# A change to a kernel

A Trainium2 kernel in raw Bass. Each change is traced through the code before it is run; then its result is given, and at the end why.

## The inputs

From the reference program:

~~~python
kernel_name = 'mk_recurrent_d1_jaxref_r8_aba9d5'
~~~

The reference program's inputs, by name, type and shape:

~~~text
L0_attn_x: float32 [4, 512, 128]
L0_attn_Wq: float32 [128, 128]
L0_attn_bq: float32 [128]
L0_attn_Wl: float32 [128, 32]
L0_attn_bl: float32 [32]
L0_attn_Wk: float32 [32, 128]
L0_attn_bk: float32 [128]
L0_attn_Wv: float32 [32, 128]
L0_attn_bv: float32 [128]
L0_attn_Wo: float32 [128, 128]
L0_attn_bo: float32 [128]
L0_ffn_Wqkv: float32 [6, 128, 3072]
L0_ffn_q_scale: float32 [6, 64]
L0_ffn_k_scale: float32 [6, 64]
L0_ffn_Wo: float32 [6, 1024, 128]
L0_ffn_ln_g: float32 [6, 128]
L0_ffn_ln_b: float32 [6, 128]
L0_ffn_W1: float32 [6, 128, 682]
L0_ffn_b1: float32 [6, 682]
L0_ffn_W2: float32 [6, 341, 128]
L0_ffn_b2: float32 [6, 128]
~~~

## The kernel

This version passes the check below. Parts that the changes do not touch are left out, as marked.

~~~python
import concourse.bass as bass
from concourse import mybir
from contextlib import ExitStack
import numpy as np
B, S, D = 4, 512, 128
T = B * S
NT = T // 128
H = 16
DH = D // H
LAT = D // 4
DEPTH = 6
HD = 64
INNER = H * HD
PAIRS = INNER // 128
W = 32
NW = S // W
HID = int(D * 4 * 2 / 3)
HT = HID // 128
TAIL = HID - HT * 128
HN = HT + 1
NU = B * HN
NPAR = 5 + 2 * HN
NEG = -1e30
def gated_stack_kernel(nc, x, wq0, wl0, wk0, wv0, vec0, wog0, qkv, wo, par, w1, w2,
                       rot, mask, const, out):
    f32, bf16 = mybir.dt.float32, mybir.dt.bfloat16
    ALU, ACT, AX = mybir.AluOpType, mybir.ActivationFunctionType, mybir.AxisListType
    ds = bass.ds
    ctx = ExitStack()
    with ctx:
        def sb(name, shape, dt=f32):
            return ctx.enter_context(nc.sbuf_tensor(name, shape, dt))
        def sem(name):
            return ctx.enter_context(nc.semaphore(name))
        xT = sb("xT", [128, T])
        xs = sb("xs", [128, B, S])
        rot_sb = sb("rot_sb", [128, 4, S])
        mask_sb = sb("mask_sb", [128, 1024], bf16)
        const_sb = sb("const_sb", [128, 608])
# ... lines 40 to 47 left out
        wo_sb = sb("wo_sb", [128, 128])
        par_all = sb("par_all", [128, DEPTH * NPAR])
        par_sb = sb("par_sb", [128, NPAR])
        w1_sb = sb("w1_sb", [128, 2 * HID])
        w2_sb = sb("w2_sb", [128, HN, 128])
        big = sb("big", [128, 18 * T])
        def region(n, k=1):
            return big[:, n * T:(n + k) * T]
        qE, kE, uq, uk, xsw, qr, kr, sqq, sqk, P0, P1, oT = (region(n) for n in range(12))
        V = [region(12).rearrange("p (w c) -> p w c", c=128), region(13).rearrange("p (w c) -> p w c", c=128)]
        xsw = xsw.rearrange("p (w c) -> p w c", c=128)
        P = (P0, P1)
        Pv = [t.rearrange("p (h w c) -> p h w c", h=2, c=64) for t in P]
        PD = region(14, 4).rearrange("p (h w s b l) -> p h w s b l", h=2, s=2, b=B, l=W)
        rq_row = sb("rq_row", [128, 2, NW + 1, W])
# ... lines 63 to 66 left out
        SKEW = NW + 2
# ... lines 68 to 85 left out
        PT = [region(n, 2).rearrange("p (c k t) -> p c k t", c=4, k=2) for n in (8, 10, 12)]
# ... lines 87 to 108 left out
        s_dram = nc.dram_tensor("scored_out", [128, T], f32, kind="Internal").ap()
        scratch = nc.dram_tensor("piece_scratch", [2, 3, 128, 512], bf16, kind="Internal").ap()
        X = ctx.enter_context(nc.psum_tensor("X", [128, 2048], f32))
        Y = ctx.enter_context(nc.psum_tensor("Y", [128, 2048], f32))
        def pairs(t, h):
            a = t[:, h]
            return bass.AP(a.tensor, a.offset, [list(a.ap[0]), [W, NW], [1, 2 * W]])
        def bank(t, n, k=1):
            return t[:, 512 * n:512 * (n + k)]
        ld_x, ld_c, ld_w0 = [sem(f"ld_x{q}") for q in range(4)], sem("ld_c"), sem("ld_w0")
        init_v, init_p = sem("init_v"), sem("init_p")
        i_var, i_rstd, i_xn, i_tr, i_xT = (sem(n) for n in ("i_var", "i_rstd", "i_xn", "i_tr", "i_xT"))
        dv = sem("dv")
        a_q, a_lat, a_latA, a_k, a_vmm, a_pc, a_v, a_qf, a_kf = (
            sem(n) for n in ("a_q", "a_lat", "a_latA", "a_k", "a_vmm", "a_pc", "a_v", "a_qf", "a_kf"))
        a_scr, a_st, a_s, a_mx, a_mp, a_mt, a_mr, a_mrow = (
            sem(n) for n in ("a_scr", "a_st", "a_s", "a_mx", "a_mp", "a_mt", "a_mr", "a_mrow"))
        a_rT = sem("a_rT")
        a_sT, a_exp, a_pv, a_raw, a_den, a_rec, a_on, a_acc, a_out = (
            sem(n) for n in ("a_sT", "a_exp", "a_pv", "a_raw", "a_den", "a_rec", "a_on", "a_acc", "a_out"))
        ld_qkv, ld_wo, ld_rot, rot_ok = sem("ld_qkv"), sem("ld_wo"), sem("ld_rot"), sem("rot_ok")
        s_saved, ld_end, pd_zero, pd_ok, sq_ok, xs_zero = (sem(n) for n in ("s_saved", "ld_end", "pd_zero", "pd_ok", "sq_ok", "xs_zero"))
        xs_ok, xsw_ok, par_ok = sem("xs_ok"), sem("xsw_ok"), sem("par_ok")
        p_mm, p_ev = sem("p_mm"), sem("p_ev")
        v_mm, v_ev = sem("v_mm"), sem("v_ev")
        ss_mm, ss_tr, rn_ok, rq_ok, m_ok = (sem(n) for n in ("ss_mm", "ss_tr", "rn_ok", "rq_ok", "m_ok"))
        u_ok, c_ok, sh_ok, r_ok = (sem(n) for n in ("u_ok", "c_ok", "sh_ok", "r_ok"))
        s_mm, s_rd, s_sub, e_ok, d_ok, pn_ok = (sem(n) for n in ("s_mm", "s_rd", "s_sub", "e_ok", "d_ok", "pn_ok"))
        o_mm, o_ev, y_mm, y_add = (sem(n) for n in ("o_mm", "o_ev", "y_mm", "y_add"))
        ld_w = sem("ld_w")
        c_mm, c_ev, var_mm, var_ev, rs_ok, rb_mm, t_ok, xn_ok = (
            sem(n) for n in ("c_mm", "c_ev", "var_mm", "var_ev", "rs_ok", "rb_mm", "t_ok", "xn_ok"))
        h_mm, g_ok, h_ok, z_mm, z_add = (sem(n) for n in ("h_mm", "g_ok", "h_ok", "z_mm", "z_add"))
        f_g, f_p, f_tr, f_o, st = (sem(n) for n in ("f_g", "f_p", "f_tr", "f_o", "st"))
        rs, vr = sem("rs"), sem("vr")
        sm, lo, po = sem("sm"), sem("lo"), sem("po")
        passed = sem("passed")
        block = ctx.enter_context(nc.Block())
        BESIDE = 20
        AHEAD = 32 - BESIDE
        top_slots = (bank(X, 0, 2), bank(X, 2, 2), bank(Y, 0, 2))
        def stand(eng):
            eng.sem_inc(passed, 1)
        @block.sync
        def _(sp):
            xv = x.rearrange("(n p) d -> p n d", p=128)
            for q in range(4):
                sp.dma_start(x_in[:, 4 * q:4 * q + 4, :], xv[:, 4 * q:4 * q + 4, :]).then_inc(ld_x[q], 16)
            sp.dma_start(const_sb[:], const).then_inc(ld_c, 16)
            for dst, src in ((wq0_sb, wq0), (wl0_sb, wl0), (wk0_sb, wk0), (wv0_sb, wv0), (vec0_sb, vec0)):
                sp.dma_start(dst[:], src).then_inc(ld_w0, 16)
            sp.dma_start(wog_sb[:], wog0.rearrange("p (g m) -> p g m", g=4)).then_inc(ld_w0, 16)
            sp.dma_start(mask_f, mask).then_inc(ld_c, 16)
            sp.dma_start(par_all[:], par).then_inc(ld_c, 16)
            sp.dma_start(slab[:], qkv[0]).then_inc(ld_qkv, 16)
            sp.dma_start(wo_sb[:], wo[0]).then_inc(ld_wo, 16)
            sp.dma_start(w1_sb[:], w1[0]).then_inc(ld_w, 16)
            sp.dma_start(w2_sb[:, 0:HT, :], w2[0, 0:HT * 128].rearrange("(j p) n -> p j n", p=128)).then_inc(ld_w, 16)
            sp.dma_start(w2_sb[0:TAIL, HT, :], w2[0, HT * 128:HID]).then_inc(ld_w, 16)
            sp.wait_ge(init_p, 9)
            def stacks(b, par):
                for t in range(2):
                    sp.wait_ge(a_pc, 2 * b + 1 + t)
                    sp.dma_start(scratch[t].rearrange("c p t -> p c t"), pieces[:, t]).then_inc(a_scr, 16)
                sp.wait_ge(a_scr, 32 * b + 32)
                stand(sp)
                sp.wait_ge(a_sT, 32 * b + 32)
                for c in range(3):
                    for p in range(3):
                        sp.dma_start(qst[par][24 * p + 8 * c:24 * p + 8 * c + 8, :, :],
                                     scratch[0, p].rearrange("(r h) t -> r h t", h=H)).then_inc(a_st, 16)
                for c in range(3):
                    sp.dma_start(kst[par][24 * c:24 * c + 24, :, :],
                                 scratch[1].rearrange("c (r h) t -> (c r) h t", h=H)).then_inc(a_st, 16)
                sp.wait_ge(a_mr, b + 1)
                for p in range(3):
                    sp.dma_start(qst[par][96 + p:97 + p, :, :], mrows[16 * p:16 * p + 16, :]).then_inc(a_mrow, 16)
            with sp.Fori(0, B // 2) as j:
                for k in range(2):
                    stacks(2 * j + k, k)
            sp.dma_start(rot_sb[:], rot.rearrange("p (a t) -> p a t", a=4)).then_inc(ld_rot, 16)
            sp.wait_ge(a_out, B + 1)
            sp.dma_start(s_dram, s_new).then_inc(s_saved, 16)
            def next_qkv(it):
                sp.wait_ge(v_mm, 4 * it + 4)
                stand(sp)
                sp.dma_start(slab[:], qkv[it + 1]).then_inc(ld_qkv, 16)
            def next_wo(it):
                sp.wait_ge(y_mm, 4 * it + 4)
                stand(sp)
                sp.dma_start(wo_sb[:], wo[it + 1]).then_inc(ld_wo, 16)
            with sp.Fori(0, DEPTH - 1) as L:
                next_qkv(L * PAIRS)
                next_qkv(L * PAIRS + 1)
                with sp.Fori(0, PAIRS - 2) as hp:
                    next_qkv(L * PAIRS + hp + 2)
                    next_wo(L * PAIRS + hp)
                sp.wait_ge(r_ok, 2 * PAIRS * L + 2 * PAIRS)
                stand(sp)
                sp.dma_start(rot_sb[:], rot.rearrange("p (a t) -> p a t", a=4)).then_inc(ld_rot, 16)
                next_wo(L * PAIRS + PAIRS - 2)
                next_wo(L * PAIRS + PAIRS - 1)
                sp.wait_ge(z_mm, 4 * L + 4)
                stand(sp)
                sp.dma_start(w1_sb[:], w1[L + 1]).then_inc(ld_w, 16)
                sp.dma_start(w2_sb[:, 0:HT, :],
                             w2[L + 1, 0:HT * 128].rearrange("(j p) n -> p j n", p=128)).then_inc(ld_w, 16)
                sp.dma_start(w2_sb[0:TAIL, HT, :], w2[L + 1, HT * 128:HID]).then_inc(ld_w, 16)
            next_qkv((DEPTH - 1) * PAIRS)
            next_qkv((DEPTH - 1) * PAIRS + 1)
            with sp.Fori(0, PAIRS - 3) as hp:
                next_qkv((DEPTH - 1) * PAIRS + hp + 2)
                next_wo((DEPTH - 1) * PAIRS + hp)
            next_wo((DEPTH - 1) * PAIRS + PAIRS - 3)
            next_wo((DEPTH - 1) * PAIRS + PAIRS - 2)
            sp.wait_ge(y_mm, 4 * DEPTH * PAIRS)
            sp.wait_ge(s_saved, 16)
            sp.dma_start(sT, s_dram).then_inc(ld_end, 16)
# ... lines 227 to 233 left out
        def _(pe):
            def mm(o, l, r, start=True, stop=True, **k):
                return pe.matmul(o, l, r, start=start, stop=stop, **k)
            pe.wait_ge(ld_c, 48)
            pe.wait_ge(init_v, 7)
            for n in range(NT):
                pe.wait_ge(i_xn, n + 1)
                pe.transpose(Y[:, n * 128:n * 128 + 128], x_n[:, n, :], ident).then_inc(i_tr, 1)
            pe.wait_ge(ld_w0, 96)
            pe.wait_ge(i_xT, 4)
            pe.sem_inc(a_sT, 64)
            pe.sem_inc(s_mm, 2)
            pe.sem_inc(o_mm, 1)
            def l0_qk(b):
                xb = xT[:, ds(b * S, S)]
                mm(bank(Y, 0), wq0_sb[:], xb).then_inc(a_q, 1)
                mm(bank(Y, 1)[0:LAT], wl0_sb[:], xb).then_inc(a_lat, 1)
                pe.wait_ge(a_latA, b + 1)
                pe.wait_ge(a_qf, b + 1)
                mm(bank(Y, 0), wk0_sb[:], latA[0:LAT, :]).then_inc(a_k, 1)
            def l0_v(b):
                for k in range(4):
                    i = mm(bank(Y, 2)[:, 128 * k:128 * k + 128], latA[0:LAT + 1, 128 * k:128 * k + 128], wv0_sb[:])
                i.then_inc(a_vmm, 1)
            def l0_top(b, par, n):
                h, q = n // 4, n % 4
                if n == 0:
                    pe.wait_ge(a_kf, b + 1)
                    pe.wait_ge(a_st, 192 * b + 192)
                if n >= 2:
                    pe.wait_ge(a_mx, 64 * b + n - 1)
                mm(bank(Y, n % 2), qst[par][0:72, h, 128 * q:128 * q + 128], kst[par][0:72, h, :]).then_inc(a_s, 1)
            def l0_top2(b, par, m, first):
                if m == 0:
                    pe.wait_ge(a_kf, b + 1)
                    pe.wait_ge(a_st, 192 * b + 192)
                if m >= 3:
                    pe.wait_ge(a_mx, 64 * b + 2 * m - 4)
                for n in (2 * m, 2 * m + 1):
                    h, q = n // 4, n % 4
                    mm(top_slots[(m - first) % 3][:, 512 * (n % 2):512 * (n % 2) + 512],
                       qst[par][0:72, h, 128 * q:128 * q + 128], kst[par][0:72, h, :]).then_inc(a_s, 1)
            def l0_rows(b):
                pe.wait_ge(a_mp, b + 1)
                stand(pe)
                for q in range(4):
                    i = pe.transpose(bank(Y, 0).bitcast(bf16)[0:48, 128 * q:128 * q + 128],
                                     mpc[:, q].rearrange("p c h -> p (c h)"), identb[:])
                i.then_inc(a_mt, 1)
                pe.wait_ge(a_mr, b + 1)
# ... lines 284 to 297 left out
            def l0_unit(b, par, lot, c):
                if lot == 0 and c == 0:
                    pe.wait_ge(a_mrow, 48 * b + 48)
                h, n = 4 * (lot // 2) + c, 4 * lot + c
                if n >= 2:
                    pe.wait_ge(a_exp, 32 * b + n - 1)
                for k in range(2):
                    t = 2 * (lot % 2) + k
                    i = mm(bank(X, 2 * (n % 2) + k), kst[par][0:99, h, 128 * t:128 * t + 128], qst[par][0:99, h, :])
                i.then_inc(a_sT, 1)
                if c % 2 and lot:
                    l0_pv(b, lot - 1, c // 2)
            def l0_out(b, g):
                pe.wait_ge(a_on, 4 * b + g + 1)
                if g == 0:
                    pe.wait_ge(a_out, b + 1)
                i = mm(bank(Y, 3), wog_sb[:, g, :], onorm[:, g, :], start=g == 0, stop=g == 3)
                if g == 3:
                    i.then_inc(a_acc, 1)
# ... lines 317 to 346 left out
            YB = (1, 2, 3, 0)
            def project(it, t, ns=range(4)):
                if t == 0:
                    pe.wait_ge(ld_qkv, 16 * it + 16)
                for n in ns:
                    b = YB[n]
                    if t == 0:
                        pe.wait_ge(y_add, 4 * it + n + 1)
                    else:
                        pe.wait_ge(p_ev, 8 * it + n + 1)
                    mm(bank(Y, b), slab[:, t, :], xs[:, b, :]).then_inc(p_mm, 1)
            def project_v(it):
                for w in range(NW):
                    if w % 4 == 0:
                        pe.wait_ge(p_ev, 8 * it + 5 + (3, 0, 1, 2)[w // 4])
                    i = mm(Y[:, 128 * w:128 * w + 128], xsw[:, w, :], slab[:, 2, :])
                    if w % 4 == 3:
                        i.then_inc(v_mm, 1)
            def norms(it):
                pe.wait_ge(v_ev, 4 * it + 1)
                pe.wait_ge(sq_ok, 2 * it + 2)
                for t in range(2):
                    for b in range(B):
                        i = mm(bank(Y, 0)[32 * b:32 * b + 32], headsum[:, t, :], (sqq, sqk)[t][:, S * b:S * b + S],
                               start=t == 0, stop=t == 1)
                i.then_inc(ss_mm, 1)
            BESIDE_S = {(0, 7): (0, 3)}
            def scores(it, beside=False):
                pe.wait_ge(o_ev, 4 * it + 4)
                for n in range(4):
                    mm(bank(X, n), identb[:], mask_sb[:, 512 * (n % 2):512 * (n % 2) + 512])
                pe.wait_ge(r_ok, 2 * it + 2)
                stand(pe)
                for h in range(2):
                    for w in range(NW):
# ... lines 382 to 406 left out
            def out_project(it, next_in_banks):
                pe.wait_ge(ld_wo, 16 * it + 16)
                for n, b in enumerate(YB):
                    pe.wait_ge(o_ev, 4 * it + n + 9)
                    pe.wait_ge(y_add, 4 * it + n + 9)
                    if next_in_banks:
                        pe.wait_ge(v_ev, 4 * it + 9 + b)
                        if b == 0:
                            pe.wait_ge(ss_tr, it + 3)
                    mm(bank(Y, b), wo_sb[:], oT[:, S * n:S * n + S]).then_inc(y_mm, 1)
# ... lines 417 to 423 left out
                def start(it):
                    pe.wait_ge(ss_tr, it + 1)
                    pe.wait_ge(v_ev, 4 * it + 4)
                def step(it, par):
                    pe.wait_ge(s_rd, 2 * it)
                    start(it)
                    project(it + 1, 0, range(3))
                    scores(it, True)
                    project(it + 1, 1, range(0, 4))
                    outputs(it - 1, 1 - par, it)
                    project_v(it + 1)
                    norms(it + 1)
                    out_project(it - 1, True)
# ... lines 437 to 467 left out
                def down(b):
                    if b >= 2:
                        pe.wait_ge(z_add, 4 * L + b + 3)
                    for j in range(HN):
                        pe.wait_ge(h_ok, NU * L + HN * b + j + 1)
                        k = 128 if j < HT else TAIL
                        i = mm(bank(Y, 2 + b % 2), w2_sb[0:k, j, :], hid[0:k, b % 2, j, :], start=j == 0, stop=j == HT)
                    i.then_inc(z_mm, 1)
# ... lines 476 to 494 left out
        def _(act):
            def copy(o, i):
                return act.activation(o, i, ACT.Copy)
# ... lines 498 to 504 left out
            def l0_latent(b):
                act.wait_ge(a_lat, b + 1)
                act.activation(latA[0:LAT, :], bank(Y, 1)[0:LAT], ACT.Identity,
                               bias=vec0_sb[0:LAT, 3:4]).then_inc(a_latA, 1)
            def l0_exps(b):
                for lot in range(8):
                    if lot >= 3:
                        act.wait_ge(a_pv, 8 * b + lot - 2)
                    for c in range(4):
                        n = 4 * lot + c
                        act.wait_ge(a_sT, 32 * b + n + 65)
                        act.activation(PT[lot % 3][:, c], bank(X, 2 * (n % 2), 2).rearrange("p (k t) -> p k t", k=2),
                                       ACT.Exp).then_inc(a_exp, 1)
                act.wait_ge(a_acc, b + 1)
                act.activation(s_new[:, ds(b * S, S)], bank(Y, 3), ACT.Identity, bias=vec0_sb[:, 2:3]).then_inc(a_out, 1)
            l0_latent(0)
            with act.Fori(0, B - 1) as b:
# ... lines 522 to 524 left out
            def project(it, t, ns=range(4), first=False):
                if not first and ns[0] == 0:
                    act.wait_ge(u_ok, 2 * it + t - 1)
                    act.wait_ge(c_ok, 2 * it + t - 1)
                for n in ns:
                    b = (1, 2, 3, 0)[n]
                    act.wait_ge(p_mm, 8 * it + 4 * t + n + 1)
                    copy((qE, kE)[t][:, S * b:S * b + S], bank(Y, b)).then_inc(p_ev, 1)
            def squares(it):
                for t in range(2):
                    act.wait_ge(p_ev, 8 * it + 4 * t + 4)
                    act.activation((sqq, sqk)[t], (qE, kE)[t], ACT.Square).then_inc(sq_ok, 1)
            def diagonal(it, par, bs):
                act.wait_ge(pn_ok, 2 * it + 2)
                act.wait_ge(o_mm, 4 * it + 1)
                for b in bs:
                    r = slice(32 * b, 32 * b + 32)
                    copy(PD[r, :, :, :, b, :].rearrange("p h w s l -> p (h w s) l"),
                         P[par][r].rearrange("p (n l) -> p n l", l=W)).then_inc(pd_ok, 1)
            def project_v(it, par):
                for c in range(4):
                    act.wait_ge(v_mm, 4 * it + c + 1)
                    copy(V[par][:, 4 * c:4 * c + 4, :], bank(Y, c).rearrange("p (w c) -> p w c", c=128)).then_inc(v_ev, 1)
            def exps(it, par, h):
                act.wait_ge(s_sub, 2 * it + h + 1)
                Ph = P[par][:, 1024 * h:1024 * h + 1024]
                act.activation(Ph, Ph, ACT.Exp).then_inc(e_ok, 1)
            def outputs(it):
                for n in range(4):
                    act.wait_ge(o_mm, 4 * it + n + 2)
                    copy(oT[:, S * n:S * n + S], bank(X, n)).then_inc(o_ev, 1)
            def first_step(it):
                project(it + 1, 0)
                project(it + 1, 1)
                squares(it + 1)
                exps(it, 0, 0)
                project_v(it + 1, 1)
                exps(it, 0, 1)
                diagonal(it, 0, (0, 1))
            def step(it, par):
                project(it + 1, 0)
                diagonal(it - 1, 1 - par, (2, 3))
                project(it + 1, 1, (0,))
                exps(it, par, 0)
                project(it + 1, 1, (1, 2, 3))
                exps(it, par, 1)
                squares(it + 1)
                outputs(it - 1)
                project_v(it + 1, 1 - par)
                diagonal(it, par, (0, 1))
            with act.Fori(0, DEPTH) as L:
                act.wait_ge(z_add, 4 * L + 4)
                copy(xs[0:64, :, :], xT[0:64].rearrange("p (b t) -> p b t", b=B)).then_inc(xs_ok, 1)
                act.wait_ge(par_ok, L + 1)
                project(L * PAIRS, 0, first=True)
                project(L * PAIRS, 1, first=True)
                squares(L * PAIRS)
# ... lines 582 to 595 left out
                for b in range(B):
                    act.wait_ge(c_mm, 4 * L + b + 1)
                    act.activation(xsq[:, S * b:S * b + S], bank(Y, b), ACT.Square)
                    act.activation(xc[:, S * b:S * b + S], bank(Y, b), ACT.Identity,
                                   scale=par_sb[:, 2:3]).then_inc(c_ev, 1)
                for b in range(B):
                    act.wait_ge(t_ok, 4 * L + b + 1)
                    act.activation(xn[:, S * b:S * b + S], xn[:, S * b:S * b + S], ACT.Identity,
                                   bias=par_sb[:, 3:4]).then_inc(xn_ok, 1)
                slots = (bank(X, 0, 2), bank(X, 2, 2), bank(Y, 0, 2))
                for n in range(NU):
# ... lines 607 to 611 left out
                    act.activation(gel[0:m, n % 4, :], slots[n % 3][0:m, 512:1024], ACT.Gelu,
                                   bias=par_sb[0:m, 5 + HN + j:6 + HN + j]).then_inc(g_ok, 1)
            for b in range(B):
                if b == 0:
                    act.wait_ge(z_add, 4 * DEPTH + 4)
                act.activation(gate[:, S * b:S * b + S], xT[:, S * b:S * b + S], ACT.Silu).then_inc(f_g, 1)
        @block.vector
        def _(v):
            steps = [0]
            def link(ins, s, base):
                steps[0] += 1
                ins.then_inc(s, 1)
                v.wait_ge(s, base + steps[0])
            def bcast(a, n):
                return a.unsqueeze(2).broadcast_to([128, a.shape[1], n])
            def inverse_root(r, a, t, s, base):
                i32 = mybir.dt.int32
                link(v.tensor_scalar(r.bitcast(i32), a.bitcast(i32), -0.5, float(0x5F3759DF), ALU.mult, ALU.add), s, base)
                for _ in range(4):
                    link(v.tensor_tensor(t, r, r, ALU.mult), s, base)
                    link(v.scalar_tensor_tensor(t, t, -0.5, a, ALU.mult, ALU.mult), s, base)
                    link(v.scalar_tensor_tensor(r, t, 1.5, r, ALU.add, ALU.mult), s, base)
            v.sem_inc(y_add, 12)
            v.sem_inc(z_add, 4)
            v.wait_ge(ld_c, 48)
            v.tensor_copy(identb[:], ident).then_inc(init_v, 1)
            v.tensor_copy(mask_sb[:], mask_f).then_inc(init_v, 1)
            v.memset(red[:], NEG).then_inc(init_v, 1)
# ... lines 640 to 651 left out
            steps[0] = 0
            link(v.tensor_scalar(var0[:], mv[:, :, 1], 1e-5, None, ALU.add), dv, NT)
            inverse_root(rstd0[:], var0[:], var0t[:], dv, NT)
            for n in range(NT):
                v.tensor_scalar(x_n[:, n, :], x_in[:, n, :], mv[:, n, 0:1], rstd0[:, n:n + 1],
                                ALU.subtract, ALU.mult).then_inc(i_xn, 1)
            v.wait_ge(ld_w0, 96)
            def split(t, src, base):
                for c in range(3):
                    link(v.tensor_copy(pieces[:, t, c, :], src), lo, base)
                    if c < 2:
                        link(v.tensor_tensor(src, src, pieces[:, t, c, :], ALU.subtract), lo, base)
            def l0_qk(b):
                steps[0], base = 0, 17 * b
                v.wait_ge(a_q, b + 1)
                link(v.tensor_scalar(qf, bank(Y, 0), vec0_sb[:, 0:1], float(DH) ** -0.5, ALU.add, ALU.mult), lo, base)
                v.sem_inc(a_qf, 1)
                split(0, qf, base)
                v.sem_inc(a_pc, 1)
                v.wait_ge(a_k, b + 1)
                link(v.tensor_scalar(kf, bank(Y, 0), vec0_sb[:, 1:2], None, ALU.add), lo, base)
                v.sem_inc(a_kf, 1)
                split(1, kf, base)
                v.sem_inc(a_pc, 1)
            def l0_v(b):
                v.wait_ge(a_vmm, b + 1)
                v.tensor_copy(V32[:, :, :, 0:DH], bank(Y, 2).rearrange("p (k h c) -> p k h c", k=4, c=DH)).then_inc(a_v, 1)
            def l0_top(b, ns):
                for n in ns:
                    v.wait_ge(a_s, 64 * b + n + 1)
                    v.tensor_reduce(mx0[:, n // 4, n % 4:n % 4 + 1], bank(Y, n % 2), AX.X, ALU.max).then_inc(a_mx, 1)
            def l0_top2(b, ms, first):
                for m in ms:
                    n = 2 * m
                    v.wait_ge(a_s, 64 * b + n + 2)
                    v.tensor_reduce(mx0[:, n // 4, n % 4:n % 4 + 2], top_slots[(m - first) % 3].rearrange("p (q t) -> p q t", q=2),
                                    AX.X, ALU.max).then_inc(a_mx, 2)
# ... lines 689 to 702 left out
            def l0_group(b, g):
                v.wait_ge(a_pv, 8 * b + 2 * g + 2)
                if g:
                    v.wait_ge(a_on, 4 * b + g)
                v.tensor_copy(raw, bank(Y, 2)).then_inc(a_raw, 1)
                v.wait_ge(a_raw, 4 * b + g + 1)
                v.transpose(rawT[:].rearrange("p w c -> p (w c)"), raw).then_inc(a_rT, 1)
                v.wait_ge(a_rT, 4 * b + g + 1)
                v.reciprocal(rq0[:], rawT[:, :, DH]).then_inc(a_den, 1)
                v.wait_ge(a_den, 4 * b + g + 1)
                v.transpose(rden.rearrange("p (w c) -> p w c", c=32), bcast(rq0[:], 32)).then_inc(a_rec, 1)
            def l0_step(b):
                l0_qk(b + 1)
                l0_group(b, 0)
                l0_group(b, 1)
                l0_top(b + 1, range(0, 28 - BESIDE))
                l0_group(b, 2)
                l0_top(b + 1, range(28 - BESIDE, AHEAD))
                l0_group(b, 3)
                l0_top2(b + 1, range(AHEAD // 2, 22), AHEAD // 2)
                l0_v(b + 1)
                l0_top2(b + 1, range(22, 32), AHEAD // 2)
                l0_rows(b + 1)
# ... lines 726 to 733 left out
            def softmax_top(it, par, h):
                Ph = P[par][:, 1024 * h:1024 * h + 1024]
                v.wait_ge(s_mm, 2 * it + h + 1 + 2)
                v.wait_ge(m_ok, 2 * it + h + 1)
                v.tensor_tensor(Ph, X[:, 1024 * h:1024 * h + 1024], Ph, ALU.mult).then_inc(s_rd, 1)
                v.wait_ge(s_rd, 2 * it + h + 1)
                base = 12 * it
                link(v.tensor_reduce(skew(red, h), Ph.rearrange("p (n c) -> p n c", c=32), AX.X, ALU.max,
                                     apply_transpose=True), sm, base)
                link(v.tensor_tensor(mx[:, h, :], red[:, h, 0:NW], red[:, h, NW + 1:2 * NW + 1], ALU.max), sm, base)
                link(v.transpose(mx_row[:, h, 0:NW, :], bcast(mx[:, h, :], 32)), sm, base)
                v.tensor_tensor(Pv[par][:, h], Pv[par][:, h], pairs(mx_row, h), ALU.subtract).then_inc(s_sub, 1)
            def softmax_sums(it, par, h):
                base = 12 * it
                v.wait_ge(e_ok, 2 * it + h + 1)
                link(v.tensor_reduce(skew(rsum, h), P[par][:, 1024 * h:1024 * h + 1024].rearrange("p (n c) -> p n c", c=32),
                                     AX.X, ALU.add, apply_transpose=True), sm, base)
                link(v.tensor_tensor(dn[:, h, :], rsum[:, h, 0:NW], rsum[:, h, NW + 1:2 * NW + 1], ALU.add), sm, base)
                link(v.reciprocal(rd[:, h, :], dn[:, h, :]), sm, base)
                v.transpose(dn_row[:, h, 0:NW, :], bcast(rd[:, h, :], 32)).then_inc(d_ok, 1)
            def skew(t, h):
                return t[:, h, :].rearrange("p (s k) -> p k s", s=2)[:, 0:NW, :]
            SWAP = [(i + 16) % 32 for i in range(32)]
            def cos_part(it, t):
                v.wait_ge(p_ev, 8 * it + 4 * t + 4)
                v.wait_ge(s_mm, 2 * it + 2)
                v.tensor_tensor((qr, kr)[t].rearrange("p (b t) -> p b t", b=B),
                                (qE, kE)[t].rearrange("p (b t) -> p b t", b=B),
                                rot_sb[:, 2 * t:2 * t + 1, :].broadcast_to([128, B, S]), ALU.mult).then_inc(c_ok, 1)
            def sin_part(it, t):
                v.wait_ge(u_ok, 2 * it + t + 1)
                stand(v)
                v.stream_shuffle((uq, uk)[t], (uq, uk)[t], SWAP).then_inc(sh_ok, 1)
            def norms_read(it):
                v.wait_ge(ss_mm, it + 1)
                v.transpose(ss_t[:].rearrange("p w c -> p (w c)"), bank(Y, 0)).then_inc(ss_tr, 1)
            def norms(it):
                v.wait_ge(ss_tr, it + 1)
                c, base, steps[0] = steps[0], 14 * it, 0
                link(v.tensor_scalar(ssg[:], ss_t[:, :, 0:4].rearrange("p w c -> p c w"), 1e-24, None, ALU.max), rs, base)
                flat = "p c w -> p (c w)"
                inverse_root(rn[:].rearrange(flat), ssg[:].rearrange(flat), ssw[:], rs, base)
                assert steps[0] == 14
                steps[0] = c
                for h in range(2):
                    v.transpose(rq_row[:, h, 0:NW, :], bcast(rn[:, h, :], 32)).then_inc(rq_ok, 1)
            xw = xT[:, :].rearrange("p (b w l) -> p w b l", b=B, l=W)
            def add_y(it):
                for n, b in enumerate((1, 2, 3, 0)):
                    v.wait_ge(y_mm, 4 * it + n + 1)
                    v.wait_ge(y_add, 4 * it + n + 9)
                    v.tensor_tensor(xw[:, 4 * n:4 * n + 4], bank(Y, b).rearrange("p (w b l) -> p w b l", w=4, b=B),
                                    xw[:, 4 * n:4 * n + 4], ALU.add).then_inc(y_add, 1)
            def first_step(it):
                steps[0] = 0
                softmax_top(it, 0, 0)
                cos_part(it + 1, 0)
                sin_part(it + 1, 0)
                cos_part(it + 1, 1)
                sin_part(it + 1, 1)
                norms_read(it + 1)
                norms(it + 1)
                softmax_top(it, 0, 1)
                softmax_sums(it, 0, 0)
                softmax_sums(it, 0, 1)
                assert steps[0] == 12
            def step(it, par):
                steps[0] = 0
                softmax_top(it, par, 0)
                softmax_top(it, par, 1)
                cos_part(it + 1, 0)
                softmax_sums(it, par, 0)
                sin_part(it + 1, 0)
                softmax_sums(it, par, 1)
                cos_part(it + 1, 1)
                sin_part(it + 1, 1)
                norms_read(it + 1)
                add_y(it - 1)
                norms(it + 1)
                assert steps[0] == 12
            v.wait_ge(ld_c, 48)
            v.wait_ge(xs_zero, 1)
            v.wait_ge(i_xT, 4)
            v.wait_ge(a_out, B + 1)
            x4 = xT[:, :].rearrange("p (b t) -> p b t", b=B)
            with v.Fori(0, DEPTH) as L:
                v.wait_ge(z_add, 4 * L + 4)
                v.tensor_copy(par_sb[:], par_all[:, ds(L * NPAR, NPAR)]).then_inc(par_ok, 1)
                v.tensor_copy(xs[64:128, :, 1:S], x4[64:128, :, 0:S - 1]).then_inc(xs_ok, 1)
                v.wait_ge(par_ok, L + 1)
                v.wait_ge(ld_rot, 16 * L + 16)
                for t in range(2):
                    r = rot_sb[:, 2 * t:2 * t + 2, :]
                    v.tensor_scalar(r, r, par_sb[:, t:t + 1], None, ALU.mult).then_inc(rot_ok, 1)
                v.wait_ge(xs_ok, 4 * L + 2)
                v.tensor_copy(xsw.rearrange("p w (b l) -> p w b l", b=B),
                              xs[:].rearrange("p b (w l) -> p w b l", w=NW)).then_inc(xsw_ok, 1)
                v.wait_ge(rot_ok, 2 * L + 2)
                cos_part(L * PAIRS, 0)
                sin_part(L * PAIRS, 0)
                cos_part(L * PAIRS, 1)
                sin_part(L * PAIRS, 1)
                norms_read(L * PAIRS)
                norms(L * PAIRS)
                first_step(L * PAIRS)
# ... lines 839 to 865 left out
                for b in range(B):
                    v.wait_ge(rb_mm, 4 * L + b + 1)
                    v.tensor_tensor(xn[:, S * b:S * b + S], bank(Y, b), xc[:, S * b:S * b + S], ALU.mult).then_inc(t_ok, 1)
                slots = (bank(X, 0, 2), bank(X, 2, 2), bank(Y, 0, 2))
                def add_z(b):
                    v.wait_ge(z_mm, 4 * L + b + 1)
                    v.scalar_tensor_tensor(xT[:, S * b:S * b + S], bank(Y, 2 + b % 2), par_sb[:, 4:5],
                                           xT[:, S * b:S * b + S], ALU.add, ALU.add).then_inc(z_add, 1)
                for b in range(B):
                    for j in range(HN):
# ... lines 876 to 880 left out
                        v.scalar_tensor_tensor(hid[0:m, b % 2, j, :], slots[n % 3][0:m, 0:512], par_sb[0:m, 5 + j:6 + j],
                                               gel[0:m, n % 4, :], ALU.add, ALU.mult).then_inc(h_ok, 1)
                        if j == HN - 1 and b:
                            add_z(b - 1)
                add_z(B - 1)
            v.wait_ge(ld_end, 32)
            for b in range(B):
                v.wait_ge(f_g, b + 1)
                v.tensor_tensor(fin[:, S * b:S * b + S], sT[:, S * b:S * b + S], gate[:, S * b:S * b + S], ALU.mult).then_inc(f_p, 1)
            for q in range(4):
                v.wait_ge(f_tr, q + 1)
# ... lines 892 to 894 left out
        def _(pool):
            n = 0
            def fill(a, value):
                nonlocal n
                pool.memset(a, value).then_inc(init_p, 1)
                n += 1
                pool.wait_ge(init_p, n)
            for p in range(2):
                fill(qst[p][64:96, :, :], 0.0)
# ... lines 904 to 907 left out
                    fill(V32[:, :, :, DH:32], 1.0)
            fill(xs[64:128, :, 0:1], 0.0)
            pool.sem_inc(xs_zero, 1)
            pool.wait_ge(init_v, 7)
            with pool.Fori(0, B) as b:
                for g in range(4):
                    pool.wait_ge(a_rec, 4 * b + g + 1)
                    pool.tensor_tensor(onorm[:, g, :], raw, rden, ALU.mult).then_inc(a_on, 1)
            def sin_part(it, t):
                pool.wait_ge(p_ev, 8 * it + 4 * t + 4)
                pool.tensor_tensor((uq, uk)[t].rearrange("p (b t) -> p b t", b=B),
                                   (qE, kE)[t].rearrange("p (b t) -> p b t", b=B),
                                   rot_sb[:, 2 * t + 1:2 * t + 2, :].broadcast_to([128, B, S]), ALU.mult).then_inc(u_ok, 1)
            def join(it, t):
                pool.wait_ge(c_ok, 2 * it + t + 1)
                pool.wait_ge(sh_ok, 2 * it + t + 1)
                pool.tensor_tensor((qr, kr)[t], (qr, kr)[t], (uq, uk)[t], ALU.add).then_inc(r_ok, 1)
            def norms(it, par):
                pool.wait_ge(rs, 14 * it + 14)
                stand(pool)
                pool.tensor_scalar(rk8[:], rn[:, 2:4, :], 8.0, None, ALU.mult).then_inc(po, 1)
                pool.wait_ge(po, it + 1)
                for h in range(2):
                    pool.wait_ge(rq_ok, 2 * it + h + 1)
                    pool.tensor_tensor(Pv[par][:, h], rk8[:, h, :].unsqueeze(2).broadcast_to([128, NW, 64]),
                                       pairs(rq_row, h), ALU.mult).then_inc(m_ok, 1)
            def normalise(it, par, h):
                pool.wait_ge(d_ok, 2 * it + h + 1)
                pool.tensor_tensor(Pv[par][:, h], Pv[par][:, h], pairs(dn_row, h), ALU.mult).then_inc(pn_ok, 1)
            def first_step(it):
                sin_part(it + 1, 0)
                sin_part(it + 1, 1)
                join(it + 1, 0)
                join(it + 1, 1)
                norms(it + 1, 1)
                normalise(it, 0, 0)
                normalise(it, 0, 1)
            def step(it, par):
                sin_part(it + 1, 0)
                sin_part(it + 1, 1)
                normalise(it, par, 0)
                join(it + 1, 0)
                normalise(it, par, 1)
                join(it + 1, 1)
                pool.wait_ge(pd_ok, 4 * it)
                norms(it + 1, 1 - par)
            pool.wait_ge(a_out, B + 1)
            pool.wait_ge(s_saved, 16)
            pool.memset(region(14, 4), 0.0).then_inc(pd_zero, 1)
            pool.wait_ge(pd_zero, 1)
            with pool.Fori(0, DEPTH) as L:
                pool.wait_ge(rot_ok, 2 * L + 2)
                sin_part(L * PAIRS, 0)
                sin_part(L * PAIRS, 1)
                join(L * PAIRS, 0)
                join(L * PAIRS, 1)
                norms(L * PAIRS, 0)
                first_step(L * PAIRS)
                with pool.Fori(0, PAIRS // 2 - 1) as j:
                    for k in range(2):
                        step(L * PAIRS + j * 2 + k + 1, 1 - k)
# ... lines 969 to 971 left out
def _constants():
# ... lines 973 to 975 left out
    t = np.arange(S, dtype=f)
    fr = (t[:, None] * inv[None, :]).astype(f)
    base = ((half + f(0.4 * HD)) / f(1.4 * HD)).astype(f)
    sc = (base[None, :] ** ((t - f(S // 2)) / f(W // 2))[:, None]).astype(f)
# ... lines 980 to 983 left out
    idx, sign = np.tile(idx, 2), np.tile(sign, 2).astype(f)
    rot = []
# ... lines 986 to 988 left out
    rot = np.concatenate(rot, axis=1).astype(f)
# ... lines 990 to 992 left out
    m = np.tile(np.concatenate([own, nxt], axis=1), (1, NW))
    m[:, -W:] = NEG
    mask = np.tile(m, (4, 1)).astype(f)
# ... lines 996 to 1006 left out
def _layout(i):
# ... lines 1008 to 1021 left out
    par = np.zeros((DEPTH, 128, NPAR), f)
    par[:, :, 0] = np.tile(g["L0_ffn_q_scale"][:, order], (1, 2))
    par[:, :, 1] = np.tile(g["L0_ffn_k_scale"][:, order], (1, 2))
# ... lines 1025 to 1029 left out
    rot, mask, const = _constants()
# ... lines 1031 to 1034 left out
        par=par.transpose(1, 0, 2).reshape(128, DEPTH * NPAR), w1=g["L0_ffn_W1"], w2=g["L0_ffn_W2"],
        rot=rot, mask=mask, const=const)
def kernel(**inputs):
    import concourse.bacc as bacc
    from concourse.bass_utils import run_bass_kernel_spmd
    nc = bacc.Bacc("TRN2", target_bir_lowering=False, num_devices=1)
    arrays = {k: np.ascontiguousarray(a) for k, a in _layout(inputs).items()}
    args = {k: nc.dram_tensor(k, a.shape, mybir.dt.from_np(a.dtype), kind="ExternalInput").ap() for k, a in arrays.items()}
    out = nc.dram_tensor("out", (T, D), mybir.dt.float32, kind="ExternalOutput").ap()
    gated_stack_kernel(nc, **args, out=out)
    r = run_bass_kernel_spmd(nc, [arrays], core_ids=[0])
    return r.results[0]["out"].reshape(B, S, D)
~~~

## The check

Each version is built for the chip and then run in the instruction-level simulator with its race detector on. The run must end, and the outputs must be finite and agree with the reference within bounds. A version can fail by a data race, a semaphore race, a deadlock, NaN or inf, wrong values, a read of memory that it has not written, or a refusal by the build. The simulator fills memory that was never written with NaN and refuses most reads of bytes that still belong to an earlier tile.

## Change 1, to the kernel above

~~~diff
--- before.py
+++ after.py
@@ -48,6 +48,8 @@
         wo_sb = sb("wo_sb", [128, 128])
         par_all = sb("par_all", [128, DEPTH * NPAR])
         par_sb = sb("par_sb", [128, NPAR])
+        parsw_all = sb("parsw_all", [128, DEPTH * NPAR])
+        parsw_sb = sb("parsw_sb", [128, 2])
         w1_sb = sb("w1_sb", [128, 2 * HID])
         w2_sb = sb("w2_sb", [128, HN, 128])
         big = sb("big", [128, 18 * T])
@@ -136,6 +138,7 @@
         s_mm, s_rd, s_sub, e_ok, d_ok, pn_ok = (sem(n) for n in ("s_mm", "s_rd", "s_sub", "e_ok", "d_ok", "pn_ok"))
         o_mm, o_ev, y_mm, y_add = (sem(n) for n in ("o_mm", "o_ev", "y_mm", "y_add"))
         ld_w = sem("ld_w")
+        sw_q, sw_k = sem("sw_q"), sem("sw_k")
         c_mm, c_ev, var_mm, var_ev, rs_ok, rb_mm, t_ok, xn_ok = (
             sem(n) for n in ("c_mm", "c_ev", "var_mm", "var_ev", "rs_ok", "rb_mm", "t_ok", "xn_ok"))
         h_mm, g_ok, h_ok, z_mm, z_add = (sem(n) for n in ("h_mm", "g_ok", "h_ok", "z_mm", "z_add"))
@@ -152,6 +155,20 @@
         @block.sync
         def _(sp):
             xv = x.rearrange("(n p) d -> p n d", p=128)
+            def swapped(dst, src, s):
+                for g in range(8):
+                    sp.dma_start(dst[16 * g:16 * g + 16], src[16 * (g ^ 1):16 * (g ^ 1) + 16]).then_inc(s, 16)
+            def load_rot():
+                rv = rot.rearrange("p (a t) -> p a t", a=4)
+                for t in range(2):
+                    sp.dma_start(rot_sb[:, 2 * t, :], rv[:, 2 * t, :]).then_inc(ld_rot, 16)
+                    swapped(rot_sb[:, 2 * t + 1, :], rv[:, 2 * t + 1, :], ld_rot)
+            def swaps(it):
+                for t in range(2):
+                    sp.wait_ge(p_ev, 8 * it + 4 * t + 4)
+                    sp.wait_ge(r_ok, 2 * it + 2)
+                    stand(sp)
+                    swapped((uq, uk)[t], (qE, kE)[t], (sw_q, sw_k)[t])
             for q in range(4):
                 sp.dma_start(x_in[:, 4 * q:4 * q + 4, :], xv[:, 4 * q:4 * q + 4, :]).then_inc(ld_x[q], 16)
             sp.dma_start(const_sb[:], const).then_inc(ld_c, 16)
@@ -160,6 +177,7 @@
             sp.dma_start(wog_sb[:], wog0.rearrange("p (g m) -> p g m", g=4)).then_inc(ld_w0, 16)
             sp.dma_start(mask_f, mask).then_inc(ld_c, 16)
             sp.dma_start(par_all[:], par).then_inc(ld_c, 16)
+            swapped(parsw_all[:], par, ld_c)
             sp.dma_start(slab[:], qkv[0]).then_inc(ld_qkv, 16)
             sp.dma_start(wo_sb[:], wo[0]).then_inc(ld_wo, 16)
             sp.dma_start(w1_sb[:], w1[0]).then_inc(ld_w, 16)
@@ -186,7 +204,7 @@
             with sp.Fori(0, B // 2) as j:
                 for k in range(2):
                     stacks(2 * j + k, k)
-            sp.dma_start(rot_sb[:], rot.rearrange("p (a t) -> p a t", a=4)).then_inc(ld_rot, 16)
+            load_rot()
             sp.wait_ge(a_out, B + 1)
             sp.dma_start(s_dram, s_new).then_inc(s_saved, 16)
             def next_qkv(it):
@@ -198,14 +216,16 @@
                 stand(sp)
                 sp.dma_start(wo_sb[:], wo[it + 1]).then_inc(ld_wo, 16)
             with sp.Fori(0, DEPTH - 1) as L:
-                next_qkv(L * PAIRS)
-                next_qkv(L * PAIRS + 1)
+                for k in range(2):
+                    swaps(L * PAIRS + k)
+                    next_qkv(L * PAIRS + k)
                 with sp.Fori(0, PAIRS - 2) as hp:
+                    swaps(L * PAIRS + hp + 2)
                     next_qkv(L * PAIRS + hp + 2)
                     next_wo(L * PAIRS + hp)
-                sp.wait_ge(r_ok, 2 * PAIRS * L + 2 * PAIRS)
+                sp.wait_ge(r_ok, 2 * PAIRS * L + 2 * PAIRS + 2)
                 stand(sp)
-                sp.dma_start(rot_sb[:], rot.rearrange("p (a t) -> p a t", a=4)).then_inc(ld_rot, 16)
+                load_rot()
                 next_wo(L * PAIRS + PAIRS - 2)
                 next_wo(L * PAIRS + PAIRS - 1)
                 sp.wait_ge(z_mm, 4 * L + 4)
@@ -214,11 +234,14 @@
                 sp.dma_start(w2_sb[:, 0:HT, :],
                              w2[L + 1, 0:HT * 128].rearrange("(j p) n -> p j n", p=128)).then_inc(ld_w, 16)
                 sp.dma_start(w2_sb[0:TAIL, HT, :], w2[L + 1, HT * 128:HID]).then_inc(ld_w, 16)
-            next_qkv((DEPTH - 1) * PAIRS)
-            next_qkv((DEPTH - 1) * PAIRS + 1)
+            for k in range(2):
+                swaps((DEPTH - 1) * PAIRS + k)
+                next_qkv((DEPTH - 1) * PAIRS + k)
             with sp.Fori(0, PAIRS - 3) as hp:
+                swaps((DEPTH - 1) * PAIRS + hp + 2)
                 next_qkv((DEPTH - 1) * PAIRS + hp + 2)
                 next_wo((DEPTH - 1) * PAIRS + hp)
+            swaps(DEPTH * PAIRS - 1)
             next_wo((DEPTH - 1) * PAIRS + PAIRS - 3)
             next_wo((DEPTH - 1) * PAIRS + PAIRS - 2)
             sp.wait_ge(y_mm, 4 * DEPTH * PAIRS)
@@ -234,7 +257,7 @@
         def _(pe):
             def mm(o, l, r, start=True, stop=True, **k):
                 return pe.matmul(o, l, r, start=start, stop=stop, **k)
-            pe.wait_ge(ld_c, 48)
+            pe.wait_ge(ld_c, 176)
             pe.wait_ge(init_v, 7)
             for n in range(NT):
                 pe.wait_ge(i_xn, n + 1)
@@ -375,7 +398,7 @@
                 pe.wait_ge(o_ev, 4 * it + 4)
                 for n in range(4):
                     mm(bank(X, n), identb[:], mask_sb[:, 512 * (n % 2):512 * (n % 2) + 512])
-                pe.wait_ge(r_ok, 2 * it + 2)
+                pe.wait_ge(r_ok, 2 * it + 4)
                 stand(pe)
                 for h in range(2):
                     for w in range(NW):
@@ -575,7 +598,7 @@
             with act.Fori(0, DEPTH) as L:
                 act.wait_ge(z_add, 4 * L + 4)
                 copy(xs[0:64, :, :], xT[0:64].rearrange("p (b t) -> p b t", b=B)).then_inc(xs_ok, 1)
-                act.wait_ge(par_ok, L + 1)
+                act.wait_ge(par_ok, 2 * L + 2)
                 project(L * PAIRS, 0, first=True)
                 project(L * PAIRS, 1, first=True)
                 squares(L * PAIRS)
@@ -633,7 +656,7 @@
                     link(v.scalar_tensor_tensor(r, t, 1.5, r, ALU.add, ALU.mult), s, base)
             v.sem_inc(y_add, 12)
             v.sem_inc(z_add, 4)
-            v.wait_ge(ld_c, 48)
+            v.wait_ge(ld_c, 176)
             v.tensor_copy(identb[:], ident).then_inc(init_v, 1)
             v.tensor_copy(mask_sb[:], mask_f).then_inc(init_v, 1)
             v.memset(red[:], NEG).then_inc(init_v, 1)
@@ -734,7 +757,7 @@
             def softmax_top(it, par, h):
                 Ph = P[par][:, 1024 * h:1024 * h + 1024]
                 v.wait_ge(s_mm, 2 * it + h + 1 + 2)
-                v.wait_ge(m_ok, 2 * it + h + 1)
+                v.wait_ge(m_ok, 2 * it + h + 3)
                 v.tensor_tensor(Ph, X[:, 1024 * h:1024 * h + 1024], Ph, ALU.mult).then_inc(s_rd, 1)
                 v.wait_ge(s_rd, 2 * it + h + 1)
                 base = 12 * it
@@ -753,22 +776,19 @@
                 v.transpose(dn_row[:, h, 0:NW, :], bcast(rd[:, h, :], 32)).then_inc(d_ok, 1)
             def skew(t, h):
                 return t[:, h, :].rearrange("p (s k) -> p k s", s=2)[:, 0:NW, :]
-            SWAP = [(i + 16) % 32 for i in range(32)]
             def cos_part(it, t):
                 v.wait_ge(p_ev, 8 * it + 4 * t + 4)
                 v.wait_ge(s_mm, 2 * it + 2)
                 v.tensor_tensor((qr, kr)[t].rearrange("p (b t) -> p b t", b=B),
                                 (qE, kE)[t].rearrange("p (b t) -> p b t", b=B),
                                 rot_sb[:, 2 * t:2 * t + 1, :].broadcast_to([128, B, S]), ALU.mult).then_inc(c_ok, 1)
-            def sin_part(it, t):
-                v.wait_ge(u_ok, 2 * it + t + 1)
-                stand(v)
-                v.stream_shuffle((uq, uk)[t], (uq, uk)[t], SWAP).then_inc(sh_ok, 1)
             def norms_read(it):
                 v.wait_ge(ss_mm, it + 1)
                 v.transpose(ss_t[:].rearrange("p w c -> p (w c)"), bank(Y, 0)).then_inc(ss_tr, 1)
             def norms(it):
                 v.wait_ge(ss_tr, it + 1)
+                v.wait_ge(m_ok, 2 * it + 2)
+                stand(v)
                 c, base, steps[0] = steps[0], 14 * it, 0
                 link(v.tensor_scalar(ssg[:], ss_t[:, :, 0:4].rearrange("p w c -> p c w"), 1e-24, None, ALU.max), rs, base)
                 flat = "p c w -> p (c w)"
@@ -788,9 +808,7 @@
                 steps[0] = 0
                 softmax_top(it, 0, 0)
                 cos_part(it + 1, 0)
-                sin_part(it + 1, 0)
                 cos_part(it + 1, 1)
-                sin_part(it + 1, 1)
                 norms_read(it + 1)
                 norms(it + 1)
                 softmax_top(it, 0, 1)
@@ -803,15 +821,13 @@
                 softmax_top(it, par, 1)
                 cos_part(it + 1, 0)
                 softmax_sums(it, par, 0)
-                sin_part(it + 1, 0)
                 softmax_sums(it, par, 1)
                 cos_part(it + 1, 1)
-                sin_part(it + 1, 1)
                 norms_read(it + 1)
                 add_y(it - 1)
                 norms(it + 1)
                 assert steps[0] == 12
-            v.wait_ge(ld_c, 48)
+            v.wait_ge(ld_c, 176)
             v.wait_ge(xs_zero, 1)
             v.wait_ge(i_xT, 4)
             v.wait_ge(a_out, B + 1)
@@ -819,20 +835,19 @@
             with v.Fori(0, DEPTH) as L:
                 v.wait_ge(z_add, 4 * L + 4)
                 v.tensor_copy(par_sb[:], par_all[:, ds(L * NPAR, NPAR)]).then_inc(par_ok, 1)
+                v.tensor_copy(parsw_sb[:], parsw_all[:, ds(L * NPAR, 2)]).then_inc(par_ok, 1)
                 v.tensor_copy(xs[64:128, :, 1:S], x4[64:128, :, 0:S - 1]).then_inc(xs_ok, 1)
-                v.wait_ge(par_ok, L + 1)
-                v.wait_ge(ld_rot, 16 * L + 16)
+                v.wait_ge(par_ok, 2 * L + 2)
+                v.wait_ge(ld_rot, 288 * L + 288)
                 for t in range(2):
-                    r = rot_sb[:, 2 * t:2 * t + 2, :]
-                    v.tensor_scalar(r, r, par_sb[:, t:t + 1], None, ALU.mult).then_inc(rot_ok, 1)
+                    for r, c in ((rot_sb[:, 2 * t, :], par_sb), (rot_sb[:, 2 * t + 1, :], parsw_sb)):
+                        v.tensor_scalar(r, r, c[:, t:t + 1], None, ALU.mult).then_inc(rot_ok, 1)
                 v.wait_ge(xs_ok, 4 * L + 2)
                 v.tensor_copy(xsw.rearrange("p w (b l) -> p w b l", b=B),
                               xs[:].rearrange("p b (w l) -> p w b l", w=NW)).then_inc(xsw_ok, 1)
-                v.wait_ge(rot_ok, 2 * L + 2)
+                v.wait_ge(rot_ok, 4 * L + 4)
                 cos_part(L * PAIRS, 0)
-                sin_part(L * PAIRS, 0)
                 cos_part(L * PAIRS, 1)
-                sin_part(L * PAIRS, 1)
                 norms_read(L * PAIRS)
                 norms(L * PAIRS)
                 first_step(L * PAIRS)
@@ -908,19 +923,21 @@
                     fill(V32[:, :, :, DH:32], 1.0)
             fill(xs[64:128, :, 0:1], 0.0)
             pool.sem_inc(xs_zero, 1)
+            pool.sem_inc(r_ok, 2)
+            pool.sem_inc(m_ok, 2)
             pool.wait_ge(init_v, 7)
             with pool.Fori(0, B) as b:
                 for g in range(4):
                     pool.wait_ge(a_rec, 4 * b + g + 1)
                     pool.tensor_tensor(onorm[:, g, :], raw, rden, ALU.mult).then_inc(a_on, 1)
             def sin_part(it, t):
-                pool.wait_ge(p_ev, 8 * it + 4 * t + 4)
+                pool.wait_ge((sw_q, sw_k)[t], 128 * it + 128)
                 pool.tensor_tensor((uq, uk)[t].rearrange("p (b t) -> p b t", b=B),
-                                   (qE, kE)[t].rearrange("p (b t) -> p b t", b=B),
+                                   (uq, uk)[t].rearrange("p (b t) -> p b t", b=B),
                                    rot_sb[:, 2 * t + 1:2 * t + 2, :].broadcast_to([128, B, S]), ALU.mult).then_inc(u_ok, 1)
             def join(it, t):
                 pool.wait_ge(c_ok, 2 * it + t + 1)
-                pool.wait_ge(sh_ok, 2 * it + t + 1)
+                pool.wait_ge(u_ok, 2 * it + t + 1)
                 pool.tensor_tensor((qr, kr)[t], (qr, kr)[t], (uq, uk)[t], ALU.add).then_inc(r_ok, 1)
             def norms(it, par):
                 pool.wait_ge(rs, 14 * it + 14)
@@ -956,7 +973,7 @@
             pool.memset(region(14, 4), 0.0).then_inc(pd_zero, 1)
             pool.wait_ge(pd_zero, 1)
             with pool.Fori(0, DEPTH) as L:
-                pool.wait_ge(rot_ok, 2 * L + 2)
+                pool.wait_ge(rot_ok, 4 * L + 4)
                 sin_part(L * PAIRS, 0)
                 sin_part(L * PAIRS, 1)
                 join(L * PAIRS, 0)
~~~

### Trace

1. Hunks in order.
   - New SBUF `parsw_all` and `parsw_sb`.
   - New semaphores `sw_q`, `sw_k`.
   - SP helpers `swapped`, `load_rot`, `swaps`.
   - Eight `parsw_all` DMAs on `ld_c`.
   - `load_rot()` in two places.
   - `swaps` calls before each `next_qkv`, and one alone before the last `next_wo` pair.
   - Rot reload wait +2.
   - `ld_c` waits 48 to 176.
   - PE `r_ok` wait and V `m_ok` wait +2.
   - `par_ok` doubled, `rot_ok` doubled, `ld_rot` 288 per layer.
   - V `sin_part` and its shuffle removed; V `norms` gains an `m_ok` wait.
   - Pool starts `r_ok` and `m_ok` at 2.
   - Pool `sin_part` waits `sw_*` and works in place on `uq`/`uk`; `join` waits `u_ok`.

2. Space and shapes. HID = int(341.33) = 341, HT = 2, TAIL = 85, HN = 3, NPAR = 11. `parsw_all` is 66 floats, 264 bytes; growth is small. Two more semaphores keep the printed list under the 256 on the core, of which some are reserved.

3. Is the arithmetic the same? The old code formed u[i] = q[i]*rot[i] and took u[(i+16)%32] in each group of 32. The new `src[16 * (g ^ 1):...]` pairs g = 0 with 1, 2 with 3, up to 6 with 7: partition 5 gets 21, partition 40 gets 56. The new product is q[s(i)] * rot[s(i)] * par[s(i)], with `parsw_sb[:, t]` holding the swapped scale. Slots 2t stay unswapped and use `par_sb`. Columns L*11 and L*11+1 are the two scales that `par[:, :, 0]` and `par[:, :, 1]` fill. Same value.

4. DMA counts. `ld_c`: const, mask, par make 48, plus 8*16 = 128, giving 176; every printed wait asks for the full total, so no partial count can satisfy one. `ld_rot`: per t, 16 + 128 = 144, times 2 = 288; V waits 288, 576, ..., 1728. `sw_q` gets 128 per iteration, and the pool waits 128*it + 128; at it = 47 that is 6144. Can a later batch's increments fill an earlier wait? `swaps(it+1)` waits `r_ok >= 2*it + 4`, which needs both joins of it, which follow the pool's `sw_*` waits. Not possible. The same holds for `ld_rot`: the reload waits for joins that follow V's wait.

5. `r_ok` offsets. It starts at 2, and each iteration adds 2. `swaps(it)` at 2*it+2 means joins through it-1: it = 0 passes at 2; it = 1 needs 4. So the old reader of `uq`, the pool join of it-1, is finished before the DMA overwrites it. `scores` at 2*it+4 means joins of it. The reload at 16L+18 means 16L+16 joins, and each follows `u_ok` and `c_ok`, so both readers of `rot_sb` are done.

6. Is `qE` safe while the DMA reads it? ACT `project(it, t)` waits `u_ok 2*it+t-1`, which is `sin_part(it-1, t)`. That ran after `sw_*` reached its full count, so the DMA's read has finished. For `first=True`, ACT has passed `z_add 4*L+4`; the earlier layer's joins precede PE's scores and so that count. Before the DMA reads, SP waits `p_ev 8*it+4*t+4`: all four copies.

7. In-place pool multiply. It reads and writes `uq` at the same elements, both operands in SBUF. The broadcast rot slice is the same form as before. `join` now waits `u_ok`, a true completion across the Q7 cores, as the Trainium skill asks in its GPSIMD engine reference where partitions may be shared.

8. Removed waits. V lost `u_ok 2*it+t+1`, which also placed V after pool `norms` of the previous iteration. What leaned on it?
   - `rn`, `rq_row`: V `norms(it)` now waits `m_ok 2*it+2`, that is 2 + 2*it increments, pool `norms(it-1)` complete, including the earlier `rk8` read (followed by a `po` wait). it = 0 passes at 2.
   - `dn_row`: pool `normalise(it-1)` reads it, and V `softmax_sums(it)` rewrites it. The delicate case is after `first_step`, where the pool runs `norms(it+1)` before `normalise(it)`. V `softmax_sums(it+1)` waits `e_ok`, and ACT's `exps(it+1)` comes after `diagonal(it, ..)`, which waits `pn_ok 2*it+2`. Closed there.
   - P buffers: `softmax_top` waits `m_ok 2*it+h+3`, which with the start of 2 is pool write h of it.

9. The pool lost `p_ev` and `sh_ok`. `p_ev` is still reached through SP: SP waits it, issues the DMA, and the pool waits for the DMA. `sh_ok` ordered the pool behind V; `c_ok` is from the same V queue, and `normalise` and `norms` wait their own `d_ok`, `rs`, `rq_ok`. PE's `scores` writes X, guarded by `s_rd 2*it` in `step`, not by V's shuffle.

10. Can SP deadlock? At it = 0: `swaps(0)` needs `p_ev` 4 and 8 and `r_ok` 2, from projections that need only slab 0. Then `next_qkv(0)`. `swaps(1)` needs `p_ev` 16 (slab 1, just loaded) and joins of 0, which need sw counts already issued. Middle, hp: SP waits `p_ev(hp+2)`, `v_mm(hp+2)`, `y_mm(hp)`; PE's `step(hp+1)` produces `project(hp+2)`, then `project_v(hp+2)`, then `out_project(hp)`, the same order. PE `scores(hp+1)` needs joins of hp+1, fed by `swaps(hp+1)` one trip earlier. ACT `project(it+1, 1, (0,))` needs `u_ok 2*it+2`, which is `sin_part(it, 1)`, also an earlier trip. Last layer: hp 0..4 covers swaps 2..6, then `swaps(47)`, whose slab came from `next_qkv(46)`; wo loads for 46 and 47 follow. `out_project(45)` has its weights from the hp = 4 trip. No cycle.

11. First write to `uq` and `uk` (regions 2, 3). Formerly the pool wrote them after `s_saved`; now SP's DMA writes them with SP having waited only `a_out, B + 1` and `p_ev`. Is the `s_new` save still reading there? The definition of `s_new` is left out. The pool's `s_saved` wait stands directly before `memset(region(14, 4))`, while V writes `xsw` (4) and `qr`/`kr` with no printed `s_saved` wait, which points to `s_new` outside the low regions. The printed lines show no overlap. Layer-0 readers of low regions end before `a_out`.

12. Parameters: `par_ok` rises by 2 per layer, waits 2*L+2 on V and ACT. `parsw_sb` has V as sole writer and reader; the next write follows the `rot_ok 4*L+4` wait. V and pool `rot_ok` waits match four increments per layer.

13. At layer ends the regions may be reused by the MLP; `swaps` of the next layer waits `p_ev`, which ACT gives after `z_add 4*L+4`, so MLP accesses are over. Trailing V, ACT and pool lines of the layer are left out.

14. Weighing: counts, offsets, values and progress all close. The riskiest access is the DMA into `uq`/`uk`, closed by `sp.wait_ge(r_ok, 2 * it + 2)`, with the unseen place of `s_new` the remaining doubt. The forecast is that this version will pass.

Verdict before the run: it passes the check (chance of passing: 82 in 100).

### Result

The version passed the check. It also gave the right result on a Trainium2 chip.

## Why change 1 passed

A near version failed with a data race:

~~~text
RaceCondition: Single-core race (core 0)
WRITE(rq_row) without proper synchronization with prior op READ(rq_row) which is Pool instruction #42, but this WRITE is only synchronized with Pool instructions through #41.
Prior Instruction I-5620 :  PL TensorTensor wait:S[rq_ok]>=R[Pool_tmp_5602] out=[dt.float32@big_set+19456:[[36864, 128], [1, 1024]]] in=[dt.float32@rk8_set+16:[[32, 128], [1, 16], [0, 64]], dt.float32@rq_row_set+544:[[1088, 128], [32, 16], [1, 64]]] op=AluOpType.mult  update:S[m_ok]++1
Current Instruction I-4789 : DVE StreamTranspose out=[dt.float32@rq_row_set+544:[[1088, 128], [1, 512]]] in=[dt.float32@rn_set+16:[[64, 128], [1, 16], [0, 32]]]  update:S[rq_ok]++1
~~~

From that version to this one:

~~~diff
--- before.py
+++ after.py
@@ -758,5 +758,5 @@
                 Ph = P[par][:, 1024 * h:1024 * h + 1024]
                 v.wait_ge(s_mm, 2 * it + h + 1 + 2)
-                v.wait_ge(m_ok, 2 * it + h + 1)
+                v.wait_ge(m_ok, 2 * it + h + 3)
                 v.tensor_tensor(Ph, X[:, 1024 * h:1024 * h + 1024], Ph, ALU.mult).then_inc(s_rd, 1)
                 v.wait_ge(s_rd, 2 * it + h + 1)
@@ -788,4 +788,6 @@
             def norms(it):
                 v.wait_ge(ss_tr, it + 1)
+                v.wait_ge(m_ok, 2 * it + 2)
+                stand(v)
                 c, base, steps[0] = steps[0], 14 * it, 0
                 link(v.tensor_scalar(ssg[:], ss_t[:, :, 0:4].rearrange("p w c -> p c w"), 1e-24, None, ALU.max), rs, base)
@@ -923,4 +925,5 @@
             pool.sem_inc(xs_zero, 1)
             pool.sem_inc(r_ok, 2)
+            pool.sem_inc(m_ok, 2)
             pool.wait_ge(init_v, 7)
             with pool.Fori(0, B) as b:
~~~

The weakest place is `rq_row`. V `norms` writes it and Pool `norms` reads it into the P buffer. Before the change, V `sin_part` waited `u_ok, 2 * it + t + 1`; that Pool work follows Pool `norms(it - 1)`, so V was also held behind its reads. Moving the swap to DMA removes that wait.

In V `first_step(it)`, `softmax_top(it, 0, 0)` comes before `norms(it + 1)`, and `softmax_top(it, 0, 1)` after. In the near version the wait `m_ok, 2 * it + h + 1` therefore covered only the h = 0 multiply before `rq_row` was rewritten. The message shows exactly this: the write is ordered through Pool #41, not #42. Both accesses start at `rq_row_set+544`, and 17 * 32 = 544 is the h = 1 half.

The passing version puts `v.wait_ge(m_ok, 2 * it + 2)` into V `norms`. With `pool.sem_inc(m_ok, 2)`, `norms(it)` needs 2 * it real increments, which are both reads of every earlier iteration; at it = 0 the head start meets it. `softmax_top` moves to `2 * it + h + 3` to keep its meaning. The rule, that a buffer may be rewritten only after its last reader's completion, comes from the message and the code.

The trace in hindsight. The forecast was right. Step 8 decided it: it noticed what the lost `u_ok` wait had ordered and closed `rn` and `rq_row` with `m_ok 2*it+2`. It did not show that `first_step` is where one half would otherwise stay open, and step 14 ranked the DMA into `uq`/`uk` as the riskier access.

Step 11 is false in "having waited only `a_out, B + 1` and `p_ev`": `swaps` also waits `r_ok, 2 * it + 2`, though at it = 0 the head start of 2 meets it.

Steps 11 and 13 rested on left-out lines, the place of `s_new` and the layer tails. The pass settles both for the simulator; the correct chip result is one run and proves no ordering.

To carry over. When a step moves from an engine to DMA and its wait goes, list every buffer that wait also protected, and check each half's last reader against the next write, including the first step, where the order differs.
